# A change to a kernel

A Trainium2 kernel in raw Bass. Each change is traced through the code before it is run; then its result is given, and at the end why.

## The kernel

This version passes the check below. Parts that the changes do not touch are left out, as marked.

~~~python
from contextlib import ExitStack, contextmanager
import numpy as np
import concourse.bass as bass
from concourse import mybir
F32 = mybir.dt.float32
I32 = mybir.dt.int32
U16 = mybir.dt.uint16
BF16 = mybir.dt.bfloat16
ALU = mybir.AluOpType
ACT = mybir.ActivationFunctionType
AX = mybir.AxisListType
P = 128
D = 128
H = 4
C = D // H
# ... lines 16 to 18 left out
GR = G * P
META = ED + 2
MSG = D + H
ROW0 = MSG + H
ROW1 = D + 1
EPS = 1e-5
NEG = -3.0e38
# ... lines 26 to 38 left out
    for step in range(ways * start):
# ... lines 40 to 43 left out
    for step in range(ways * end, n + depth - 1):
# ... lines 45 to 48 left out
    def mark(self, ins):
        ins.then_inc(self.sem, 1)
        self.k += 1
    def wait(self):
        self.eng.wait_ge(self.sem, self.base + self.k)
    def step(self, ins):
        self.mark(ins)
        self.wait()
def build(nc, x, src, dst, ea, ln1g, ln1b, wq, bq, wk, bk, wv, bv, we, wskip, bskip, wbeta,
          ln2g, ln2b, w1, b1, w2, b2, wl, bl, out):
    N, E = x.shape[0], src.shape[0]
    NGN = -(-N // GR)
    NGE = -(-E // GR)
    TE, EP = NGE * G, NGE * GR
    HI = N // P + 1
    RB = max(r for r in range(1, P + 1) if TE % r == 0)
    NB = TE // RB
    HB = -(-HI // P)
    assert N >= 3 * GR and NGE >= 4 and E % 16 == 0 and N < 65536 and TE <= 512 and HI <= 512
# ... lines 68 to 77 left out
    through_d = dram("through_d", [TE])
# ... lines 79 to 83 left out
    node_row_d = dram("node_row_d", [HI * P], I32)
    dinv_d = dram("dinv_d", [HI * P])
    with ExitStack() as top:
# ... lines 87 to 101 left out
        ident = sb("ident", [P, P])
        tri = sb("tri", [P, P])
        ones = sb("ones", [P, P])
        src_col = sb("src_col", [P, TE], I32)
        dst_col = sb("dst_col", [P, TE], I32)
        lohi = sb("lohi", [P, TE, 2])
        meta = sb("meta", [P, TE, META])
# ... lines 109 to 111 left out
        deg = sb("deg", [P, HI])
# ... lines 113 to 131 left out
        headmap = sb("headmap", [H, D])
        fix_at = sb("fix_at", [RB, NB], I32)
        through = sb("through", [P, TE])
        node_row = sb("node_row", [P, NGN, G], I32)
        dinv = sb("dinv", [P, NGN, G])
        with phase() as (ctx, t, s):
# ... lines 138 to 154 left out
            lohi_i = t("lohi_i", [P, TE, 2], I32)
# ... lines 156 to 174 left out
            thr_set, rows_set = s("thr_set"), s("rows_set")
# ... lines 176 to 300 left out
            with block:
                @block.sync
                def _(sp):
                    nodes_a_sync(sp)
                    sp.wait_ge(rows_set, 3)
# ... lines 306 to 311 left out
                    sp.dma_start(through[:], through_d.unsqueeze(0).broadcast_to([P, TE])).then_inc(thr_in, 16)
# ... lines 313 to 331 left out
                def _(pool):
                    chain = Chain(pool, pool_step)
                    g = nc.gpsimd
                    chain.mark(g.memset(ident[:], 0.0))
# ... lines 336 to 339 left out
                    chain.mark(g.affine_select(out=ident[:], in_=ident[:], compare_op=ALU.not_equal, fill=1.0, base=0,
# ... lines 341 to 350 left out
                def _(dve):
# ... lines 352 to 364 left out
                    v.tensor_copy(d16[:], dstf[:, :, 1:P + 1]).then_inc(rows_set, 1)
# ... lines 366 to 370 left out
                    v.tensor_scalar(pf[:], pf[:], NEG, None, ALU.mult).then_inc(rows_set, 1)
                    v.tensor_scalar(pb[:], pb[:], NEG, None, ALU.mult).then_inc(rows_set, 1)
# ... lines 373 to 415 left out
                    chain.step(v.tensor_tensor(wb_row[:], wb[:, 1, :], wb[:, 2, :], ALU.subtract))
# ... lines 417 to 430 left out
                def _(pe):
# ... lines 432 to 434 left out
                    for b in range(NB):
                        if b >= 2:
                            pe.wait_ge(cols_copied, b - 1)
                        t_.transpose(pbank[b % 2][:, 0:RB], srcf[:, b, :], ident[0:RB, 0:RB])
                        t_.transpose(pbank[b % 2][:, P:P + RB], dstf[:, b, 1:P + 1], ident[0:RB, 0:RB]).then_inc(cols_t, 1)
                    for b in range(NB):
                        if b >= 2:
                            pe.wait_ge(ea_copied, b - 1)
                        for j in range(ED):
                            last = t_.transpose(pbank[2 + b % 2][:, j * P:j * P + RB],
                                                eaw[:, b, :].rearrange("r (e j) -> r e j", j=ED)[:, :, j], ident[0:RB, 0:RB])
# ... lines 446 to 449 left out
                    t_.transpose(pbank[7][0:ED, 0:D], rawe[:], ident[:]).then_inc(we_t, 1)
                    for n in range(8):
                        last = t_.transpose(pbank[4 + n // 4][:, n % 4 * D:(n % 4 + 1) * D], raw[:, n, :], ident[:])
# ... lines 453 to 455 left out
                    for n in range(4):
                        last = t_.transpose(pbank[0][:, n * D:(n + 1) * D], raw2[:, n * D:(n + 1) * D], ident[:])
                    last.then_inc(w_t, 1)
                    t_.transpose(pbank[1][:, 0:D], raw[:, 8, :], ident[:]).then_inc(w_t, 1)
# ... lines 460 to 466 left out
        with phase() as (ctx, t, s):
# ... lines 468 to 475 left out
            alpha = t("alpha", [P, 2, G, H])
            v_sb = t("v_sb", [P, 2, G, D])
            penf_sb, penb_sb = t("penf_sb", [G * H, 2, P]), t("penb_sb", [G * H, 2, P])
            dst_sb = t("dst_sb", [P, 2, GR], U16)
            run_max, seg_max = t("run_max", [G * H, P]), t("seg_max", [G * H, P])
            below, weight = t("below", [G * H, P]), t("weight", [G * H, P])
            msgs = t("msgs", [P, 2, G, MSG])
            same = t("same", [P, 2, G, P])
            is_lo, is_hi = t("is_lo", [P, 2, G, P], BF16), t("is_hi", [P, 2, G, HI], BF16)
# ... lines 485 to 488 left out
            p_alpha, p_back, p_ea = p_small[0:G * H, 0:P], p_small[:, P:P + 2 * G * H], p_small[0:G * META, 256:256 + P]
            gathered = [[s(f"gathered{a}{b}") for b in range(4)] for a in range(2)]
            dst_in, pen_in, stored = ([s(f"{n}{a}") for a in range(2)] for n in ("e0_dst_in", "e0_pen_in", "e0_stored"))
            turned, z_copied, projected, valued, q_ready, scored, v_copied = (s(n) for n in ("turned", "z_copied", "projected", "valued", "q_ready", "scored", "v_copied"))
# ... lines 493 to 501 left out
            with block:
                @block.gpsimd
                def _(pool):
                    def gather(g, slot, use):
# ... lines 506 to 509 left out
                        for u in range(4):
                            at_least(pool, turned, 4 * g + u - 7)
# ... lines 512 to 520 left out
                def _(sp):
                    def half(new, old):
                        if new:
# ... lines 524 to 529 left out
                            for to, of in ((penf_sb, pen_f), (penb_sb, pen_b)):
                                rows = of[bass.ds(g * GR, GR)].rearrange("(t e) -> t e", t=G).unsqueeze(1).broadcast_to([G, H, P])
# ... lines 532 to 542 left out
                def _(pe):
                    t_ = nc.tensor
                    def turn_ea(g, slot, use):
# ... lines 546 to 548 left out
                        t_.transpose(p_ea, metag[:, slot].rearrange("p t j -> p (t j)"), ident[:]).then_inc(ea_turned, 1)
                    def turn(g, slot, use, u):
                        pe.wait_ge(gathered[slot][u], 64 * (use + 1))
                        at_least(pe, z_copied, 4 * g + u - 1)
                        for j, z in enumerate((zs, zd)):
                            for k in range(2):
                                last = t_.transpose(p_tr[u % 2][:, (2 * j + k) * P:(2 * j + k + 1) * P], z[:, slot, 2 * u + k], ident[:])
                        last.then_inc(turned, 1)
# ... lines 557 to 572 left out
                    def count(g, slot, use, u):
                        pe.wait_ge(counted, 4 * g + u + 1)
                        for k in (2 * u, 2 * u + 1):
                            first = isinstance(g, int) and g == 0 and k == 0
                            final = isinstance(g, int) and g == NGE - 1 and k == G - 1
                            last = t_.matmul(p_deg[:, 0:HI], is_lo[:, slot, k], is_hi[:, slot, k], start=first, stop=final)
# ... lines 579 to 585 left out
                    def half(new, old):
# ... lines 587 to 589 left out
                        if old:
                            pe.wait_ge(alpha_ready, old[0] + 1)
                            pe.wait_ge(ea_ready, old[0] + (2 if new else 1))
                            t_.transpose(p_alpha, alpha[:, old[1]].rearrange("p t h -> p (t h)"), ident[:]).then_inc(alpha_turned, 1)
# ... lines 594 to 596 left out
                        if old:
# ... lines 598 to 600 left out
                            t_.transpose(p_back[:, 0:G * H], weight[:], ident[0:G * H, 0:G * H])
                            t_.transpose(p_back[:, G * H:2 * G * H], seg_max[:], ident[0:G * H, 0:G * H]).then_inc(back_turned, 1)
# ... lines 603 to 623 left out
                def _(act):
                    a = nc.scalar
                    def copy_z(g, slot, use, u):
                        act.wait_ge(turned, 4 * g + u + 1)
# ... lines 628 to 636 left out
                    def half(new, old):
# ... lines 638 to 650 left out
                        if old:
                            act.wait_ge(back_turned, g + 1)
                            at_least(act, summed, 4 * (g - 1))
                            a.activation(msgs[:, slot, :, D:MSG], p_back[:, 0:G * H].rearrange("p (t h) -> p t h", t=G), ACT.Copy).then_inc(weights_ready, 1)
                            at_least(act, stored[slot], 16 * use)
                            a.activation(rows_sb[:, slot, :, MSG:ROW0], p_back[:, G * H:2 * G * H].rearrange("p (t h) -> p t h", t=G), ACT.Copy).then_inc(weights_ready, 1)
# ... lines 657 to 674 left out
                def _(dve):
                    v = nc.vector
                    def score(g, slot, use, u):
# ... lines 678 to 684 left out
                        last = v.tensor_reduce(alpha[:, slot, 2 * u:2 * u + 2].rearrange("p t h -> p (t h)"),
                                               prod[:].rearrange("p t (h c) -> p (t h) c", h=H), AX.X, ALU.add)
                        last.then_inc(alpha_ready if u == 3 else prod_ready, 1)
                    def compare(g, slot, use, u):
                        if u == 0:
                            dve.wait_ge(dst_in[slot], 16 * (use + 1))
                            at_least(dve, summed, 4 * (g - 1))
                            at_least(dve, deg_done, 4 * (g - 1))
                        for k in (2 * u, 2 * u + 1):
                            last = v.tensor_scalar(same[:, slot, k], dst_sb[:, slot, k * P:(k + 1) * P], metag[:, slot, k, META - 1:META], None, ALU.is_equal)
                        last.then_inc(same_ready, 1)
                        for k in (2 * u, 2 * u + 1):
                            v.tensor_scalar(is_lo[:, slot, k], iota16[:, 0:P], lohig[:, slot, k, 0:1], None, ALU.is_equal)
                            last = v.tensor_scalar(is_hi[:, slot, k], iota16[:, 0:HI], lohig[:, slot, k, 1:2], None, ALU.is_equal)
                        last.then_inc(counted, 1)
                    def message(g, slot, use, u):
                        if u == 0:
                            dve.wait_ge(weights_ready, 2 * g + 1)
                        dve.wait_ge(v_copied, 4 * g + u + 1)
                        w = msgs[:, slot, 2 * u:2 * u + 2, D:MSG].unsqueeze(3).broadcast_to([P, 2, H, C])
                        v.tensor_tensor(msgs[:, slot, 2 * u:2 * u + 2, 0:D].rearrange("p t (h c) -> p t h c", h=H),
                                        v_sb[:, slot, 2 * u:2 * u + 2].rearrange("p t (h c) -> p t h c", h=H), w, ALU.mult).then_inc(msg_ready, 1)
                    def scan(g, slot, use):
                        dve.wait_ge(alpha_turned, g + 1)
                        dve.wait_ge(pen_in[slot], 32 * (use + 1))
                        at_least(dve, weighted, g)
                        at_least(dve, back_turned, g)
                        v.tensor_tensor_scan(run_max[:], penf_sb[:, slot], p_alpha, NEG, ALU.add, ALU.max).then_inc(scanned, 1)
                        dve.wait_ge(scanned, 3 * g + 1)
                        v.tensor_tensor_scan(seg_max[:, ::-1], penb_sb[:, slot, ::-1], run_max[:, ::-1], NEG, ALU.add, ALU.max).then_inc(scanned, 1)
                        dve.wait_ge(scanned, 3 * g + 2)
                        v.tensor_tensor(below[:], p_alpha, seg_max[:], ALU.subtract).then_inc(scanned, 1)
                    def half(new, old):
                        if new:
                            g, slot, use = new
                            at_least(dve, ea_turned, g - 1)
                            v.tensor_copy(metag[:, slot], meta[:, bass.ds(g * G, G)]).then_inc(meta_ready, 1)
                            v.tensor_copy(lohig[:, slot], lohi[:, bass.ds(g * G, G)]).then_inc(meta_ready, 1)
                        if old:
                            scan(*old)
                            dve.wait_ge(meta_ready, 2 * old[0] + 2)
                            compare(*old, 0)
                        for u in range(4):
                            if new:
                                score(*new, u)
                            if old:
                                message(*old, u)
                                if u < 3:
                                    compare(*old, u + 1)
                    v.memset(wea1[:], 0.0).then_inc(zeroed, 1)
                    v.memset(wea[:], 0.0).then_inc(zeroed, 1)
                    chain = Chain(dve, e0_step)
                    chain.mark(v.memset(ones3[:], 1.0))
                    for row, n, parts, times in ((b2_row[:], D, b2_parts, 4), (bsk_row[0:3, :], D + 1, bsk_parts, 2)):
                        chain.step(v.tensor_copy(part1[:, 0:n], row))
                        chain.step(v.tensor_tensor(rest[:, 0:n], row, part1[:, 0:n], ALU.subtract))
                        chain.step(v.tensor_copy(part2[:, 0:n], rest[:, 0:n]))
                        chain.step(v.tensor_tensor(rest[:, 0:n], rest[:, 0:n], part2[:, 0:n], ALU.subtract))
                        chain.step(v.tensor_copy(part3[:, 0:n], rest[:, 0:n]))
                        chain.step(v.tensor_scalar(mixed3[:, 0:n], part1[:, 0:n], ident[0:3, 0:1], None, ALU.mult))
                        chain.step(v.scalar_tensor_tensor(mixed3[:, 0:n], part2[:, 0:n], ident[0:3, 1:2], mixed3[:, 0:n], ALU.mult, ALU.add))
                        chain.step(v.scalar_tensor_tensor(mixed3[:, 0:n], part3[:, 0:n], ident[0:3, 2:3], mixed3[:, 0:n], ALU.mult, ALU.add))
                        for j in range(times):
                            chain.mark(v.tensor_copy(parts[:, j * n:(j + 1) * n], mixed3[:, 0:n]))
                        chain.wait()
                    pipeline(dve, NGE, 2, half)
                    dve.wait_ge(deg_done, 4 * NGE)
                    v.tensor_copy(deg[:], p_deg[:, 0:HI]).then_inc(prod_ready, 1)
                    dve.wait_ge(prod_ready, 3 * NGE + 1)
        with phase() as (ctx, t, s):
            pbank = [ctx.enter_context(nc.psum_tensor(f"pm{n}", [P, 512], F32)) for n in range(8)]
            first_r, last_r = t("first_r", [RB, NB, ROW0]), t("last_r", [RB, NB, ROW0])
            before_r, joined = t("before_r", [RB, NB, ROW0]), t("joined", [RB, NB, ROW0])
            cum, tot = t("cum", [P, HI]), t("tot", [P, HI])
            none, row_f, dinv_f = t("none", [P, HI]), t("row_f", [P, HI]), t("dinv_f", [P, HI])
            deg1, root, some = t("deg1", [P, HI]), t("root", [P, HI]), t("some", [P, HI])
            row_i, dinv_r = t("row_i", [P, HB, P], I32), t("dinv_r", [P, HB, P])
            msg_t, den_t, max_t = t("msg_t", [D, TE]), t("den_t", [H, TE]), t("max_t", [H, TE])
            stop4, decay, gain = t("stop4", [H, TE]), t("decay", [H, TE]), t("gain", [H, TE])
            msg_c, den_c, max_c = t("msg_c", [D, TE + 1]), t("den_c", [H, TE + 1]), t("max_c", [H, TE + 1])
            top_m, wf, wb_ = t("top_m", [RB, NB, H]), t("wf", [RB, NB, H]), t("wb_", [RB, NB, H])
            part = t("part", [RB, NB, MSG])
            ends_in, tables_out, tables_in, fixed = s("m_ends_in"), s("m_tables_out"), s("m_tables_in"), s("m_fixed")
            pe_t, act_x, dve_s, powed = s("m_pe"), s("m_act"), s("m_dve"), s("m_powed")
            deg_ready, cum_ready, rows_t, rows_set = s("deg_ready"), s("cum_ready"), s("rows_t"), s("m_rows_set")
            turned, copied, exps_in, expanded, back, joined_s = s("m_turned"), s("m_copied"), s("exps_in"), s("expanded"), s("m_back"), s("m_joined")
            chained, floats = s("chained"), s("m_floats")
# ... lines 772 to 777 stand in the diff
                def _(sp):
                    ends = rows0[0:EP, :].rearrange("(b r e) c -> r b e c", b=NB, r=RB)
                    sp.dma_start(first_r[:], ends[:, :, 0, :]).then_inc(ends_in, 16)
                    sp.dma_start(last_r[:], ends[:, :, P - 1, :]).then_inc(ends_in, 16)
                    sp.wait_ge(rows_set, HB)
                    for b in range(HB):
                        n = min(P, HI - b * P)
                        for table, rows in ((node_row_d, row_i), (dinv_d, dinv_r)):
                            sp.dma_start(table[b * P * P:(b * P + n) * P].rearrange("(h l) -> h l", l=P), rows[0:n, b, :]).then_inc(tables_out, 16)
                    sp.wait_ge(tables_out, 32 * HB)
                    load_table(sp, node_row_d, node_row)
                    sp.wait_ge(tables_in, 64)
                @block.gpsimd
                def _(pool):
                    pool.wait_ge(joined_s, 1)
                    for b in range(NB):
                        pool.indirect_dma_start(out=rows0, out_offset=bass.IndirectOffsetOnAxis(ap=fix_at[:, b:b + 1], axis=0),
                                                in_=joined[:, b, :], in_offset=None, bounds_check=EP - 1, oob_is_err=False).then_inc(fixed, 16)
                    pool.wait_ge(fixed, 16 * NB)
                @block.tensor
                def _(pe):
                    t_ = nc.tensor
                    t_.matmul(pbank[0][:, 0:HI], tri[:], deg[:], start=True, stop=True)
                    t_.matmul(pbank[1][:, 0:HI], ones[:], deg[:], start=True, stop=True).then_inc(pe_t, 1)
                    pe.wait_ge(ends_in, 32)
                    for b in range(NB):
                        cols = slice(b * RB, (b + 1) * RB)
                        t_.transpose(pbank[2][:, cols], last_r[:, b, 0:D], ident[0:RB, 0:RB])
# ... lines 806 to 821 stand in the diff
                        at = b % 3 * ROW0
                        o = pbank[b // 3][0:RB, :]
                        t_.transpose(o[:, at:at + D], msg_c[:, cols], ident[:])
                        t_.transpose(o[:, at + D:at + MSG], den_c[:, cols], ident[0:H, 0:H])
                        last = t_.transpose(o[:, at + MSG:at + ROW0], max_c[:, cols], ident[0:H, 0:H])
                    last.then_inc(back, 1)
                @block.scalar
                def _(act):
# ... lines 830 to 843 stand in the diff
                    chain = Chain(dve, dve_s)
# ... lines 845 to 850 stand in the diff
                    chain.step(v.tensor_tensor(tot[:], tot[:], pbank[1][:, 0:HI], ALU.subtract))
                    chain.step(v.tensor_tensor(cum[:], tot[:], pbank[0][:, 0:HI], ALU.add))
                    chain.step(v.scalar_tensor_tensor(cum[:], cum[:], -1.0, some[:], ALU.add, ALU.mult))
                    v.tensor_tensor(cum[:], cum[:], none[:], ALU.add).then_inc(floats, 1)
                    dve.wait_ge(powed, 1)
                    chain.step(v.reciprocal(row_f[:], root[:]))
                    chain.step(v.tensor_tensor(root[:], row_f[:], row_f[:], ALU.mult))
# ... lines 858 to 881 stand in the diff
                    dve.wait_ge(exps_in, 2)
                    chain.wait()
                    v.tensor_tensor_scan(den_c[:, 1:TE + 1], decay[:], den_t[:], 0.0, ALU.mult, ALU.add).then_inc(chained, 1)
# ... lines 885 to 890 stand in the diff
                        chain.mark(v.tensor_copy(before_r[:, b, :], pbank[b // 3][0:RB, at:at + ROW0]))
                    chain.wait()
                    chain.step(v.tensor_tensor(top_m[:], first_r[:, :, MSG:ROW0], before_r[:, :, MSG:ROW0], ALU.max))
                    chain.mark(v.tensor_copy(joined[:, :, MSG:ROW0], top_m[:]))
                    v.tensor_tensor(wf[:], first_r[:, :, MSG:ROW0], top_m[:], ALU.subtract).then_inc(copied, 1)
                    v.tensor_tensor(wb_[:], before_r[:, :, MSG:ROW0], top_m[:], ALU.subtract).then_inc(copied, 1)
                    dve.wait_ge(act_x, 4)
                    for o, rows, w in ((joined, first_r, wf), (part, before_r, wb_)):
                        chain.mark(v.tensor_tensor(o[:, :, D:MSG], rows[:, :, D:MSG], w[:], ALU.mult))
                        for b in range(NB):
                            chain.mark(v.tensor_tensor(o[:, b, 0:D].rearrange("r (h c) -> r h c", h=H), rows[:, b, 0:D].rearrange("r (h c) -> r h c", h=H),
                                                       w[:, b, :].unsqueeze(2).broadcast_to([RB, H, C]), ALU.mult))
                    chain.wait()
                    v.tensor_tensor(joined[:, :, 0:MSG], joined[:, :, 0:MSG], part[:], ALU.add).then_inc(joined_s, 1)
        with phase() as (ctx, t, s):
            ps = lambda name: ctx.enter_context(nc.psum_tensor(name, [P, 512], F32))
            WAYS = 4
            x_sb = t("xb", [P, WAYS, G, D])
            agg = t("agg", [P, 2, G, ROW0])
            at_n = t("at_n", [P, 2, G], I32)
            norm = t("normb", [P, 2, 4, G])
            h_sb, z_sb = t("hb", [P, 2, G, D]), t("zb", [P, G, D])
            z_t = t("ztb", [P, 2, 4, P])
            den, recip, wa_sum = t("den", [P, G, H]), t("recip", [P, G, H]), t("wa_sum", [P, 2, G])
            attn, hat, wa_prod = t("attn", [P, 2, G, D]), t("hat", [P, 2, G, D]), t("wa_prod", [P, G, D])
            diff = t("diff", [P, G, D])
            logit, gate_e, gate_1, gate = t("logit", [P, G]), t("gate_e", [P, G]), t("gate_1", [P, G]), t("gate", [P, G])
            x_l = t("x_l", [P, 2, G, D])
            six2, mv2, var2 = t("six2", [P, G, 6]), t("mv2", [P, G, 2]), t("var2", [P, G])
            six3, mv3, var3 = t("six3", [P, G, 6]), t("mv3", [P, G, 2]), t("var3", [P, G])
            norm2 = t("norm2", [P, 2, 2, G])
            norm3 = t("norm3", [P, 2, 5, G])
            z2, z2_t = t("z2", [P, G, D]), t("z2_t", [P, 2, 4, P])
            act1 = t("act1", [P, 2, 4, 4 * P])
            x_xl = t("x_xl", [P, 2, G, D])
            x1_sb, h2_sb = t("x1b", [P, 2, G, D]), t("h2b", [P, 2, G, ROW1])
            p_zt, p_z2t = ps("p_zt"), ps("p_z2t")
            p_skip = [ps("p_skip0"), ps("p_skip1")]
            p_f1 = [ps("p_f10"), ps("p_f11")]
            p_f2 = [ps("p_f20"), ps("p_f21")]
            S = {n: s("b_" + n) for n in (
                "at_ready tab_ready h_ready z_ready zt_turned zt_copied skipped skip_ready recips attn_ready "
                "wa_ready gate_exp hat_ready xxl_ready xl_ready bn2 var2 rstd2 norm2_ready "
                "gates norm3s z2_ready z2_turned z2_copied f1_done f1_copied f2_done y_ready bn3 var3 rstd3 norm3_ready h2_ready").split()}
            x_in = [s(f"b_x_in{a}") for a in range(WAYS)]
            agg_in, x1_out, h2_out = ([s(f"b_{n}{a}") for a in range(2)] for n in ("agg_in", "x1_out", "h2_out"))
            def flow(eng, half):
                def split(*groups):
                    half(*[(v[0], v[1] % 2, 2 * v[2] + v[1] // 2, v[1], v[2]) if v else None for v in groups])
                pipeline(eng, NGN, 6, split, WAYS)
            block = nc.Block()
            with block:
                @block.sync
                def _(sp):
                    def half(load, prep, gating, mlp, ending, last):
                        if load:
                            g, slot, use, x_slot, x_use = load
                            at_least(sp, S["xxl_ready"], g - WAYS + 1)
                            hold(sp, held)
                            rows = x[bass.ds(first_row(g), GR), :].rearrange("(p t) d -> p t d", t=G)
                            sp.dma_start(x_sb[:, x_slot], rows).then_inc(x_in[x_slot], 16)
                        if ending:
                            g, slot, use, *_ = ending
                            if isinstance(g, int) and g == NGN - 1:
                                sp.wait_ge(x1_out[1 - slot], 16 * ((g - 1) // 2 + 1))
                            sp.wait_ge(S["y_ready"], 2 * g + 2)
                            hold(sp, held)
                            rows = bass.ds(first_row(g), GR)
                            sp.dma_start(x1_table[rows, :].rearrange("(p t) d -> p t d", t=G), x1_sb[:, slot]).then_inc(x1_out[slot], 16)
                        if last:
                            g, slot, use, *_ = last
                            if isinstance(g, int) and g == NGN - 1:
                                sp.wait_ge(h2_out[1 - slot], 16 * ((g - 1) // 2 + 1))
                            sp.wait_ge(S["h2_ready"], g + 1)
                            hold(sp, held)
                            sp.dma_start(h2_table[bass.ds(first_row(g), GR), :].rearrange("(p t) d -> p t d", t=G), h2_sb[:, slot]).then_inc(h2_out[slot], 16)
                    flow(sp, half)
                    for n in range(2):
                        sp.wait_ge(x1_out[n], 16 * ((NGN - n + 1) // 2))
                        sp.wait_ge(h2_out[n], 16 * ((NGN - n + 1) // 2))
# ... lines 971 to 1008 left out
                def _(pe):
                    t_ = nc.tensor
                    def turn_z2(g, slot, q):
                        pe.wait_ge(S["z2_ready"], 2 * g + q + 1)
                        at_least(pe, S["z2_copied"], 2 * g + q)
                        for k in range(4):
                            last = t_.transpose(p_z2t[:, k * P:(k + 1) * P], z2[:, 4 * q + k], ident[:])
                        last.then_inc(S["z2_turned"], 1)
                    def turn_z(g, slot, q):
                        pe.wait_ge(S["z_ready"], 2 * g + q + 1)
                        at_least(pe, S["zt_copied"], 2 * g + q)
                        for k in range(4):
                            last = t_.transpose(p_zt[:, k * P:(k + 1) * P], z_sb[:, 4 * q + k], ident[:])
# ... lines 1022 to 1129 left out
                def _(dve):
                    v = nc.vector
                    def half(load, prep, gating, mlp, ending, last):
# ... lines 1133 to 1144 left out
                        if gating:
                            g, slot, use, *_ = gating
                            dve.wait_ge(S["wa_ready"], 2 * g + 2)
                            for u in range(4):
                                dve.wait_ge(S["skipped"], 4 * g + u + 1)
                                both = p_skip[u % 2][:, 0:2 * (D + 1)].rearrange("p (t c) -> p t c", t=2)
                                v.tensor_tensor(diff[:, 2 * u:2 * u + 2], both[:, :, 0:D], attn[:, slot, 2 * u:2 * u + 2], ALU.subtract)
                                v.tensor_tensor(logit[:, 2 * u:2 * u + 2], both[:, :, D], wa_sum[:, slot, 2 * u:2 * u + 2], ALU.add).then_inc(S["skip_ready"], 1)
                        if prep:
# ... lines 1154 to 1159 left out
                            v.tensor_tensor(attn[:, slot].rearrange("p t (h c) -> p t h c", h=H), agg[:, slot, :, 0:D].rearrange("p t (h c) -> p t h c", h=H),
                                            recip[:].unsqueeze(3).broadcast_to([P, G, H, C]), ALU.mult).then_inc(S["attn_ready"], 1)
# ... lines 1162 to 1216 left out
                        if ending:
# ... lines 1218 to 1221 left out
                            v.tensor_copy(norm3[:, slot, 4], dinv[:, bass.ds(g, 1)].rearrange("p a t -> p (a t)")).then_inc(S["norm3s"], 1)
# ... lines 1223 to 1304 left out
        with phase() as (ctx, t, s):
            pbank = [ctx.enter_context(nc.psum_tensor(f"pn{n}", [P, 512], F32)) for n in range(4)]
            first_r, last_r, joined = t("first1", [RB, NB, ROW1]), t("last1", [RB, NB, ROW1]), t("joined1", [RB, NB, ROW1])
            sum_t, one_t = t("sum_t", [D, TE]), t("one_t", [1, TE])
            sum_c, one_c = t("sum_c", [D, TE + 1]), t("one_c", [1, TE + 1])
            ends_in, turned, copied, chained, back, joined_s, fixed = (s("n_" + n) for n in ("ends_in", "turned", "copied", "chained", "back", "joined", "fixed"))
            block = nc.Block()
            with block:
# ... lines 1313 to 1318 left out
                def _(pe):
                    t_ = nc.tensor
                    pe.wait_ge(ends_in, 32)
                    for b in range(NB):
                        cols = slice(b * RB, (b + 1) * RB)
                        t_.transpose(pbank[0][:, cols], last_r[:, b, 0:D], ident[0:RB, 0:RB])
                        last = t_.transpose(pbank[1][0:1, cols], last_r[:, b, D:ROW1], ident[0:RB, 0:RB])
                    last.then_inc(turned, 1)
                    pe.wait_ge(chained, 2)
                    for b in range(NB):
                        cols, at = slice(b * RB, (b + 1) * RB), b % 3 * ROW1
                        t_.transpose(pbank[2 + b // 3][0:RB, at:at + D], sum_c[:, cols], ident[:])
                        last = t_.transpose(pbank[2 + b // 3][0:RB, at + D:at + ROW1], one_c[:, cols], ident[0:1, 0:1])
                    last.then_inc(back, 1)
                @block.vector
                def _(dve):
                    v = nc.vector
                    dve.wait_ge(turned, 1)
                    v.memset(sum_c[:, 0:1], 0.0)
                    v.memset(one_c[:, 0:1], 0.0)
                    v.tensor_copy(sum_t[:], pbank[0][:, 0:TE])
                    v.tensor_copy(one_t[:], pbank[1][0:1, 0:TE]).then_inc(copied, 1)
                    dve.wait_ge(copied, 1)
                    v.tensor_tensor_scan(sum_c[:, 1:TE + 1], through[:], sum_t[:], 0.0, ALU.mult, ALU.add).then_inc(chained, 1)
                    v.tensor_tensor_scan(one_c[:, 1:TE + 1], through[0:1, :], one_t[:], 0.0, ALU.mult, ALU.add).then_inc(chained, 1)
# ... lines 1344 to 1355 left out
        with phase() as (ctx, t, s):
# ... lines 1357 to 1367 left out
            S = {n: s("c_" + n) for n in (
                "at_ready tab_ready h2_ready mixed_ready hb_ready base_ready turned copied multiplied total_ready leaky_ready out_ready").split()}
# ... lines 1370 to 1372 left out
            with block:
# ... lines 1374 to 1406 left out
                def _(act):
                    a = nc.scalar
                    def half(ahead, new):
# ... lines 1410 to 1418 left out
                        if new:
                            g, slot, use = new
                            for q in range(2):
                                act.wait_ge(S["turned"], 2 * g + q + 1)
                                at_least(act, S["multiplied"], 2 * (g - 1) + q + 1)
                                a.activation(m_t[:, q].rearrange("p a b -> p (a b)"), p_mt[q][:, :], ACT.Copy).then_inc(S["copied"], 1)
                    pipeline(act, NGN, 2, half, WAYS)
                @block.tensor
                def _(pe):
                    t_ = nc.tensor
                    def half(new):
                        g, slot, use = new
                        pe.wait_ge(S["mixed_ready"], g + 1)
                        for q in range(2):
                            at_least(pe, S["copied"], 2 * (g - 1) + q + 1)
                            for k in range(4):
                                last = t_.transpose(p_mt[q][:, k * P:(k + 1) * P], mixed[:, 4 * q + k], ident[:])
                            last.then_inc(S["turned"], 1)
                        for q in range(2):
                            pe.wait_ge(S["copied"], 2 * g + q + 1)
# ... lines 1439 to 1444 left out
                def _(dve):
                    v = nc.vector
                    def half(ahead, new, old):
                        if ahead:
# ... lines 1449 to 1452 left out
                            v.tensor_copy(dinv_g[:, slot], dinv[:, bass.ds(g, 1)].rearrange("p a t -> p (a t)")).then_inc(S["tab_ready"], 1)
                        if new:
# ... lines 1455 to 1457 left out
                            at_least(dve, S["turned"], 2 * g)
# ... lines 1459 to 1496 left out
~~~

## The check

Each version is built for the chip and then run in the instruction-level simulator with its race detector on. The run must end, and the outputs must be finite and agree with the reference within bounds. A version can fail by a data race, a semaphore race, a deadlock, NaN or inf, wrong values, a read of memory that it has not written, or a refusal by the build. The simulator fills memory that was never written with NaN and refuses most reads of bytes that still belong to an earlier tile.

## Change 1, to the kernel above

~~~diff
--- before.py
+++ after.py
@@ -772,6 +772,8 @@
             def load_table(eng, table, cols):
                 eng.dma_start(cols[:, 0:NGN - 1, :], table[0:(NGN - 1) * GR].rearrange("(g p t) -> p g t", p=P, t=G)).then_inc(tables_in, 16)
                 eng.dma_start(cols[:, NGN - 1, :], table[N - GR:N].rearrange("(p t) -> p t", t=G)).then_inc(tables_in, 16)
+            def turned_rows(b):
+                return pbank[5 if b < 2 else 0][:, b % 2 * 2 * P:(b % 2 + 1) * 2 * P]
             block = nc.Block()
             with block:
                 @block.sync
@@ -806,16 +808,15 @@
                         t_.transpose(pbank[3][0:H, cols], last_r[:, b, D:MSG], ident[0:RB, 0:RB])
                         last = t_.transpose(pbank[4][0:H, cols], last_r[:, b, MSG:ROW0], ident[0:RB, 0:RB])
                     last.then_inc(turned, 1)
-                    for b in range(HB):
-                        n = min(P, HI - b * P)
-                        pe.wait_ge(floats, 2)
-                        if b:
-                            pe.wait_ge(rows_set, b)
-                        t_.transpose(pbank[5][0:n, 0:P], cum[:, b * P:b * P + n], ident[:])
-                        t_.transpose(pbank[5][0:n, P:2 * P], dinv_f[:, b * P:b * P + n], ident[:]).then_inc(rows_t, 1)
                     pe.wait_ge(exps_in, 2)
                     t_.matmul(pbank[6][:, 0:TE], headmap[:], decay[:], start=True, stop=True)
                     t_.matmul(pbank[7][:, 0:TE], headmap[:], gain[:], start=True, stop=True).then_inc(expanded, 1)
+                    pe.wait_ge(floats, 2)
+                    for b in range(HB):
+                        n = min(P, HI - b * P)
+                        t_.transpose(turned_rows(b)[0:n, 0:P], cum[:, b * P:b * P + n], ident[:])
+                        last = t_.transpose(turned_rows(b)[0:n, P:2 * P], dinv_f[:, b * P:b * P + n], ident[:])
+                    last.then_inc(rows_t, 1)
                     pe.wait_ge(chained, 2)
                     for b in range(NB):
                         cols = slice(b * RB, (b + 1) * RB)
@@ -830,14 +831,14 @@
                     a = nc.scalar
                     act.wait_ge(deg_ready, 1)
                     a.activation(root[:], deg1[:], ACT.Sqrt).then_inc(powed, 1)
-                    act.wait_ge(tables_out, 32 * HB)
-                    load_table(act, dinv_d, dinv)
                     act.wait_ge(copied, 2)
                     a.activation(decay[:], decay[:], ACT.Exp, scale=SCALE).then_inc(act_x, 1)
                     a.activation(gain[:], gain[:], ACT.Exp, scale=SCALE).then_inc(act_x, 1)
                     act.wait_ge(copied, 4)
                     a.activation(wf[:], wf[:], ACT.Exp, scale=SCALE).then_inc(act_x, 1)
                     a.activation(wb_[:], wb_[:], ACT.Exp, scale=SCALE).then_inc(act_x, 1)
+                    act.wait_ge(tables_out, 32 * HB)
+                    load_table(act, dinv_d, dinv)
                 @block.vector
                 def _(dve):
                     v = nc.vector
@@ -845,6 +846,19 @@
                     v.tensor_scalar(deg1[:], deg[:], 1.0, None, ALU.max).then_inc(deg_ready, 1)
                     chain.mark(v.tensor_scalar(some[:], deg[:], 0.5, None, ALU.is_gt))
                     chain.mark(v.tensor_scalar(none[:], deg[:], 0.5, float(EP), ALU.is_lt, ALU.mult))
+                    dve.wait_ge(turned, 1)
+                    chain.mark(v.tensor_copy(msg_t[:], pbank[2][:, 0:TE]))
+                    chain.mark(v.tensor_copy(den_t[:], pbank[3][0:H, 0:TE]))
+                    chain.mark(v.tensor_copy(max_t[:], pbank[4][0:H, 0:TE]))
+                    chain.mark(v.memset(msg_c[:, 0:1], 0.0))
+                    chain.mark(v.memset(den_c[:, 0:1], 0.0))
+                    chain.mark(v.memset(max_c[:, 0:1], 0.0))
+                    chain.step(v.tensor_scalar(stop4[:], through[0:H, :], -1.0, -NEG, ALU.add, ALU.mult))
+                    chain.step(v.tensor_tensor_scan(max_c[:, 1:TE + 1], stop4[:], max_t[:], NEG, ALU.add, ALU.max))
+                    chain.mark(v.tensor_tensor(gain[:], max_t[:], max_c[:, 1:TE + 1], ALU.subtract))
+                    chain.step(v.tensor_tensor(decay[:], max_c[:, 0:TE], max_c[:, 1:TE + 1], ALU.subtract))
+                    v.tensor_scalar(decay[:], decay[:], 0.0, None, ALU.min).then_inc(copied, 1)
+                    v.tensor_scalar(gain[:], gain[:], 0.0, None, ALU.min).then_inc(copied, 1)
                     dve.wait_ge(pe_t, 1)
                     chain.step(v.memset(dinv_f[:], 0.0))
                     chain.step(v.tensor_tensor_scan(tot[:], dinv_f[:], pbank[1][:, 0:HI], 0.0, ALU.add, ALU.add))
@@ -858,24 +872,6 @@
                     chain.step(v.scalar_tensor_tensor(root[:], root[:], -0.5, deg1[:], ALU.mult, ALU.mult))
                     chain.step(v.scalar_tensor_tensor(root[:], root[:], 1.5, row_f[:], ALU.add, ALU.mult))
                     v.tensor_tensor(dinv_f[:], root[:], some[:], ALU.mult).then_inc(floats, 1)
-                    for b in range(HB):
-                        n = min(P, HI - b * P)
-                        dve.wait_ge(rows_t, b + 1)
-                        v.tensor_copy(row_i[0:n, b, :], pbank[5][0:n, 0:P])
-                        v.tensor_copy(dinv_r[0:n, b, :], pbank[5][0:n, P:2 * P]).then_inc(rows_set, 1)
-                    dve.wait_ge(turned, 1)
-                    chain.mark(v.tensor_copy(msg_t[:], pbank[2][:, 0:TE]))
-                    chain.mark(v.tensor_copy(den_t[:], pbank[3][0:H, 0:TE]))
-                    chain.mark(v.tensor_copy(max_t[:], pbank[4][0:H, 0:TE]))
-                    chain.mark(v.memset(msg_c[:, 0:1], 0.0))
-                    chain.mark(v.memset(den_c[:, 0:1], 0.0))
-                    chain.mark(v.memset(max_c[:, 0:1], 0.0))
-                    chain.step(v.tensor_scalar(stop4[:], through[0:H, :], -1.0, -NEG, ALU.add, ALU.mult))
-                    chain.step(v.tensor_tensor_scan(max_c[:, 1:TE + 1], stop4[:], max_t[:], NEG, ALU.add, ALU.max))
-                    chain.mark(v.tensor_tensor(gain[:], max_t[:], max_c[:, 1:TE + 1], ALU.subtract))
-                    chain.step(v.tensor_tensor(decay[:], max_c[:, 0:TE], max_c[:, 1:TE + 1], ALU.subtract))
-                    v.tensor_scalar(decay[:], decay[:], 0.0, None, ALU.min).then_inc(copied, 1)
-                    v.tensor_scalar(gain[:], gain[:], 0.0, None, ALU.min).then_inc(copied, 1)
                     dve.wait_ge(act_x, 2)
                     chain.mark(v.tensor_tensor(den_t[:], den_t[:], gain[:], ALU.mult))
                     v.tensor_tensor(decay[:], decay[:], through[0:H, :], ALU.mult).then_inc(exps_in, 2)
@@ -885,6 +881,11 @@
                     dve.wait_ge(expanded, 1)
                     chain.step(v.tensor_tensor(msg_t[:], msg_t[:], pbank[7][:, 0:TE], ALU.mult))
                     v.tensor_tensor_scan(msg_c[:, 1:TE + 1], pbank[6][:, 0:TE], msg_t[:], 0.0, ALU.mult, ALU.add).then_inc(chained, 1)
+                    dve.wait_ge(rows_t, 1)
+                    for b in range(HB):
+                        n = min(P, HI - b * P)
+                        v.tensor_copy(row_i[0:n, b, :], turned_rows(b)[0:n, 0:P])
+                        v.tensor_copy(dinv_r[0:n, b, :], turned_rows(b)[0:n, P:2 * P]).then_inc(rows_set, 1)
                     dve.wait_ge(back, 1)
                     for b in range(NB):
                         at = b % 3 * ROW0
~~~

### Trace

1. The diff, in order.
 - New helper `turned_rows(b)`: a 256-column view of `pbank[5]` for b = 0 and 1, and of `pbank[0]` for b = 2 and 3.
 - Tensor queue: the row transposes move behind the `expanded` matmuls. One `rows_t` increment replaces one per block, and the inner `rows_set` wait goes.
 - Scalar queue: the `tables_out` wait and `load_table(act, dinv_d, dinv)` move to the end.
 - Vector queue: the `msg_t`, `den_t`, `max_t`, `gain`, `decay` block moves ahead of the `pe_t` wait.
 - Vector queue: the copies into `row_i` and `dinv_r` move behind the `msg_c` scan, with a single `rows_t` wait.

2. Could the helper address past a bank? For b = 0 the slice is 0:256 and for b = 1 it is 256:512. For b = 2 and 3 the same columns repeat in bank 0. `HI <= 512` gives `HB <= 4`, so every slice fits 512 fp32 columns, and no two blocks share columns. `n = min(P, HI - b * P)` stays at 1 or more. The helper is a closure over the phase's `pbank` and is defined before the block. Bounds close.

3. Does the new Tensor order deadlock? PE issues the `pe_t` matmuls, waits `ends_in` 32, increments `turned`, then waits `exps_in` 2. DVE waits `turned` 1, raises `copied` to 2, waits `pe_t` 1, computes `cum` (`floats` 1), and waits `powed` 1. ACT supplies `powed` after `deg_ready`, which DVE raised earlier. DVE raises `floats` to 2, then waits `act_x` 2. ACT reaches these after `copied` 2, with no wait on the tables in front any more. DVE then adds 2 to `exps_in`, and PE raises `expanded` and passes `floats` 2. PE raises `rows_t` without needing `chained`. DVE's `chained` increments depend only on `exps_in` and `expanded`. Then DVE takes `rows_t` 1. No cycle appears.

4. Does ACT's late table load close a cycle? ACT waits `copied` 4, which DVE gives after `back`. `back` needs only `chained` 2 and PE. Next ACT waits `tables_out` 32 * HB. SP raises that after `rows_set` HB, which DVE gives before its `back` wait. SP's final `tables_in` 64 is the sum of two DMAs on SP and two on ACT, 16 each. It covers both loads before SP leaves the block. It closes.

5. Are the moved vector operands ready? `turned` 1 follows the last transpose into banks 2, 3 and 4, and the Trainium skill says matmuls complete in program order. `stop4` reads `through`, loaded in the first phase. The chain marks ahead of `chain.step` cover `max_t`, the zero columns, `some` and `none`, since a step waits for all earlier marks. The `max_c` scan is followed by a wait before `gain` and `decay` read it. The step on `decay` also covers `gain`, so both in-place clamps follow their writers. ACT reads them only at `copied` 2.

6. Could later vector work disturb `gain` or `decay` while ACT runs exp on them? Between `copied` 2 and `act_x` 2, DVE writes `dinv_f`, `tot`, `cum`, `row_f` and `root`. None is `gain` or `decay`. `root` is written by ACT's square root before `powed`, and DVE waits for that before using it. The multiply of `den_t` by `gain` stands behind `act_x` 2. DVE reads banks 0 and 1 while PE is idle; the `turned` wait has already passed, so PE stands at `exps_in`. No bank is shared.

7. Does a single `floats` wait protect the row transposes? The increments are one after `cum`, one after `dinv_f`, both on DVE, so 2 means both final values are written. The earlier reads of `pbank[0]` and `pbank[1]` in the `tot` and `cum` steps finished before the second. A bank 0 transpose for b = 2 thus cannot overtake the old cumulative-sum read.

8. Does one `rows_t` increment cover all blocks? It sits on the last transpose, and the in-order PE makes every earlier one complete. For HB = 1 the reads are bank 5 columns 0:256. For HB = 2 they reach 512. The vector copies per block end in `rows_set`; SP reads `row_i` and `dinv_r` at HB. Counts are 1 through HB, each from DVE. The removed intermediate `rows_set` wait guarded reuse of the same 256 columns; separate columns replace that reuse.

9. Can PE's final transposes meet the delayed row reads? DVE has raised `chained` to 2 before waiting `rows_t`. After raising `rows_t`, PE waits only `chained` 2, then writes `o = pbank[b // 3][0:RB, :]`. With b = 0 to 2 that is bank 0; with b = 3 to 5 it is bank 1. Meanwhile DVE may read `turned_rows`. For HB = 1 or 2 all those reads are bank 5, which the final transposes do not touch: a later printed phase's four banks `pbank[2 + b // 3]` bound NB to 6 for the same NB. For HB = 3 or 4, DVE reads bank 0 while PE may overwrite it, and nothing orders them: a real hazard.

10. Which HB applies? HB = 3 needs HI of at least 257, so N of at least 32768. The edge limit is TE <= 512, or at most 65536 edges with G = 8. N of 32768 would mean an average degree of at most 2, unusual for a message-passing graph. The printed lines do not give N. A drawn N of 10000 gives HI = 79 and HB = 1; N of 20000 gives HI = 157 and HB = 2. The hazard stays conditional.

11. Does the delayed `msg_c` scan or `expanded` conflict with bank 5? The scan reads bank 6 and the preceding multiply bank 7, both complete at `expanded`. PE's row transposes write bank 5, or bank 0 for the larger HB, at that time. No read of either is active then. It closes.

12. Weighing: queues drain, counts match and the moved operands are written first. The riskiest access is DVE's read of `turned_rows(b)` beside PE's final writes to banks 0 and 1. The choice `5 if b < 2` closes it for N below 32768. Above that a data race would come first. The smaller graph is the likelier input, so a pass is forecast.

Verdict before the run: it passes the check (chance of passing: 82 in 100).

### Result

The version failed with a data race.

~~~text
PsumBankConflict: PSUM bank conflict (core 0): DVE READ(pm0) and the earlier PE WRITE(pm0) both use PSUM bank 0, partitions 0-31, and nothing orders them: the earlier instruction is PE instruction #3799 and engine DVE is only synchronized with PE instructions through #3792.
Prior Instruction I-4167 :  PE Matmult out=[dt.float32@pm0_set+272:[[512, 98], [1, 128]]] in=[dt.float32@ident_set:[[128, 128], [1, 128]], dt.float32@msg_c_set+196:[[393, 128], [1, 98]]] start_tensor_calc=True stop_tensor_calc=True is_transpose=True tile_size=(128, 128) tile_position=(0, 0) 
Current Instruction I-4244 : DVE TensorCopy out=[dt.int32@row_i_set+256:[[512, 128], [1, 128]]] in=[dt.float32@pm0_set:[[512, 128], [1, 128]]] 
~~~

## Why change 1 failed

Another version passed the same check. Against the failing version:

~~~diff
--- before.py
+++ after.py
@@ -766,14 +766,14 @@
             part = t("part", [RB, NB, MSG])
             ends_in, tables_out, tables_in, fixed = s("m_ends_in"), s("m_tables_out"), s("m_tables_in"), s("m_fixed")
             pe_t, act_x, dve_s, powed = s("m_pe"), s("m_act"), s("m_dve"), s("m_powed")
-            deg_ready, cum_ready, rows_t, rows_set = s("deg_ready"), s("cum_ready"), s("rows_t"), s("m_rows_set")
+            deg_ready, rows_t, rows_set = s("deg_ready"), s("rows_t"), s("m_rows_set")
             turned, copied, exps_in, expanded, back, joined_s = s("m_turned"), s("m_copied"), s("exps_in"), s("expanded"), s("m_back"), s("m_joined")
             chained, floats = s("chained"), s("m_floats")
             def load_table(eng, table, cols):
                 eng.dma_start(cols[:, 0:NGN - 1, :], table[0:(NGN - 1) * GR].rearrange("(g p t) -> p g t", p=P, t=G)).then_inc(tables_in, 16)
                 eng.dma_start(cols[:, NGN - 1, :], table[N - GR:N].rearrange("(p t) -> p t", t=G)).then_inc(tables_in, 16)
             def turned_rows(b):
-                return pbank[5 if b < 2 else 0][:, b % 2 * 2 * P:(b % 2 + 1) * 2 * P]
+                return pbank[5 if b < 2 else 4][:, b % 2 * 2 * P:(b % 2 + 1) * 2 * P]
             block = nc.Block()
             with block:
                 @block.sync
~~~

The message decides the sizes. `row_i_set` has a row of 512 elements, so `HB` is 4, and offset 256 is block 2. The `msg_c_set` row of 393 gives `TE` = 392, hence `RB` = 98 and `NB` = 4.

For b = 2 and 3, `turned_rows` returned `pbank[0]`. The vector queue raises `chained` to 2 and only then waits `rows_t` 1 and copies the rows. After `rows_t` the tensor queue waits only `chained` 2, then writes `o = pbank[b // 3][0:RB, :]`, which is bank 0 for its first three blocks.

PE #3792 is likely the last row transpose. Three transposes per block make #3799 the first of block 2, at column 2 * 136 = 272, reading `msg_c` from 196. DVE's copy of block 2 reads bank 0 with no later wait on PE. The final transposes cover columns 0 to 407, so the stored rows can also be overwritten.

The repair's `else 4` moves those rows to bank 4, which the final transposes never write (they use banks 0 and 1). Its earlier contents were copied to `max_t` before `floats` 2. This cures the fault; dropping `cum_ready` is inert.

A chip could be harmed: the PSUM skill page says that two engines using one bank and quadrant at the same time raise `PSUM_COLLISION`, and that colliding readers mostly get wrong data. Nothing here keeps the two apart. The lost values follow from the code. Not run on a chip.

The trace in hindsight. Step 9 reached the exact pair and called it "a real hazard". Step 10 went wrong: it judged N of 32768 or more "unusual for a message-passing graph" and set that guess against the code. N is not printed, but the asserts admit `HI <= 512`. The new helper itself spells out `5 if b < 2 else 0`, a branch that matters only when `HB` exceeds 2. That edit was evidence for a large N, and the run has `HB` = 4.

Step 12 then forecast a pass from the guess. Its riskiest access was the right one: the row copies read banks 5 and 0, and PE's final writes use banks 0 and 1, so the two meet in bank 0.

Step 7 closed only the first overlap in bank 0, the cumulative-sum read, and so was no cover for the later write. In the kernel before the change, the rows used bank 5 only, and DVE copied them before raising `chained`.

To carry over. When a change moves PSUM reads behind the increment that releases another engine's next writes, compare the banks of both for every block count the asserts admit. Treat a newly written branch for the larger count as a sign that it is used, rather than dismissing it on a guessed input size.
